# A change to a kernel

A Trainium2 kernel in raw Bass. Each change is traced through the code before it is run; then its result is given, and at the end why.

## The inputs

From the reference program:

~~~python
kernel_name = 'mk_gnn_preln_d2_gnn_r8_7c22e3'
_drawn_inputs = setup_inputs
def setup_inputs(seed: int=0):
    np.random.seed(seed)
    _w = jnp.asarray
    def _rec_inputs():
        import jax
        import jax.numpy as jnp
        _gk = jax.random.key(seed)
        x = -6.415e-05 + 1 * jax.random.normal(jax.random.fold_in(_gk, 1), (6250, 512), jnp.float32)
        _s = jax.random.randint(jax.random.fold_in(_gk, 2), (50000,), 0, 6250, jnp.int32)
        _d = jax.random.randint(jax.random.fold_in(_gk, 3), (50000,), 0, 6250, jnp.int32)
        _loop = jnp.arange(6250, dtype=jnp.int32)
        src = jnp.concatenate([_s, _d, _loop])
        dst = jnp.concatenate([_d, _s, _loop])
        _o = jnp.argsort(dst, stable=True)
        src = src[_o]
        dst = dst[_o]
        edge_weight = jax.random.uniform(jax.random.fold_in(_gk, 13), (106250,), jnp.float32, 0.0, 0.999994)
        return (x, src, dst, edge_weight)
    x, src, dst, edge_weight = _rec_inputs()
    def _L0_gnn_setup():
        import jax, jax.numpy as jnp
        import numpy as np
        N_NODES = 2500
        N_EDGES = 20000
        N_IN = 512
        N_OUT = 512
        key = jax.random.key(seed)
        k1, k2, k3, k4, k5 = jax.random.split(key, 5)
        x = jax.random.normal(k1, (N_NODES, N_IN), dtype=jnp.float32)
        vals = jax.random.uniform(k2, (N_EDGES,), dtype=jnp.float32)
        bound = 1.0 / np.sqrt(N_IN)
        weight = jax.random.uniform(k3, (N_OUT, N_IN), minval=-bound, maxval=bound, dtype=jnp.float32)
        row = jax.random.randint(k4, (N_EDGES,), 0, N_NODES, dtype=jnp.int32)
        col = jax.random.randint(k5, (N_EDGES,), 0, N_NODES, dtype=jnp.int32)
        return {'x': x, 'vals': vals, 'weight': weight, 'row': row, 'col': col}
    _L0_gnn_all = _L0_gnn_setup()
    _L0_gnn_in = {k: v for k, v in _L0_gnn_all.items() if k in ('weight',)}
    del _L0_gnn_all
    def _L1_gnn_setup():
        import jax, jax.numpy as jnp
        import numpy as np
        N_NODES = 6250
        D_IN = 512
        D_OUT = 512
        N_EDGES = 50000
        key = jax.random.key(seed)
        k1, k2, k3, k4 = jax.random.split(key, 4)
        features = jax.random.normal(k1, (N_NODES, D_IN), dtype=jnp.float32)
        limit = float(np.sqrt(6.0 / (D_IN + D_OUT)))
        weight = jax.random.uniform(k2, (D_IN, D_OUT), dtype=jnp.float32, minval=-limit, maxval=limit)
        edge_index = jax.random.randint(k3, (2, N_EDGES), 0, N_NODES, dtype=jnp.int64)
        edge_vals = jax.random.uniform(k4, (N_EDGES,), dtype=jnp.float32)
        return {'features': features, 'weight': weight, 'edge_vals': edge_vals, 'edge_index': edge_index}
    _L1_gnn_all = _L1_gnn_setup()
    _L1_gnn_in = {k: v for k, v in _L1_gnn_all.items() if k in ('weight',)}
    del _L1_gnn_all
    return {'x': x, 'src': src, 'dst': dst, 'edge_weight': edge_weight, 'L0_gnn_weight': _L0_gnn_in['weight'], 'L1_gnn_weight': _L1_gnn_in['weight']}
def setup_inputs(seed=0):
    import zlib
    import numpy as np
    out = dict(_drawn_inputs(seed))
    spreads = {}
    factors = {}
    for name, (base, spread) in spreads.items():
        noise = np.random.default_rng([zlib.crc32(name.encode()), seed]).standard_normal(out[name].shape)
        drawn = base * np.exp(spread * noise) if base else spread * noise
        out[name] = jnp.asarray(drawn.astype(out[name].dtype))
    for name, factor in factors.items():
        out[name] = (out[name] * factor).astype(out[name].dtype)
    return out
~~~

## The kernel

This version passes the check below. Parts that the changes do not touch are left out, as marked.

~~~python
from contextlib import ExitStack
import concourse.bass as bass
from concourse import mybir
from concourse.alu_op_type import AluOpType as ALU
F32 = mybir.dt.float32
F16 = mybir.dt.float16
I32 = mybir.dt.int32
ACT = mybir.ActivationFunctionType
AX = mybir.AxisListType
DVE = mybir.EngineType.DVE
P = 128
NODES = 6250
D = 512
KB = D // P
EDGES = 106250
EPS = 1e-5
TILES = -(-NODES // P)
LAST = NODES - (TILES - 1) * P
EP = 125
EC = EDGES // EP
BC = 50
BLOCKS = EC // BC
GC = 10
GROUPS = BC // GC
BT = 3
SLOT_GROUP = (0, 2, 3)
UNIT_LOG = 2
UNIT = 1 << UNIT_LOG
REC = 2
UCOLS = -(-(-(-(EP * BC) // UNIT) + TILES) // P)
COLS = UCOLS * UNIT
BLOCK_UNITS = UCOLS * P
CHUNK_UNITS_LOG = 7 - UNIT_LOG
CHUNK_UNITS = 1 << CHUNK_UNITS_LOG
MAX_UNITS = (EDGES + (UNIT - 1) * BLOCKS * TILES) // UNIT
U = 12
H = U // 2
CHUNKS = -(-((MAX_UNITS + TILES * (CHUNK_UNITS - 1)) // CHUNK_UNITS) // U) * U
PASSES = CHUNKS // U
SPAN = 18
USE_AT = 11
PART_AT = (3, 5, 8, 10)
BODY = 2 * SPAN
BODIES = CHUNKS // BODY - 1
SPREAD_CHUNKS = BODIES * BODY + U
TCHUNKS = -(-CHUNKS // P) * P
SPILL = CHUNKS * CHUNK_UNITS
OH = BC * TILES
ZW = OH // 2
ZR = 5
UROW = UNIT * REC
TABLE_ROWS = 3 * ZW * P // UROW
TW = TILES + 1
MASKS = 6
assert BT * (BLOCKS - 1) == TILES - 1 and EP * EC == EDGES and BLOCKS * BC == EC and GROUPS * GC == BC
assert BODY % U == 0 and 3 * H == SPAN and 2 * BODIES + 1 == TILES and SPREAD_CHUNKS <= CHUNKS
assert OH % 2 == 0 and ZW % ZR == 0 and SPILL + BLOCKS * BLOCK_UNITS <= TABLE_ROWS
assert EP * BC + TILES * (UNIT - 1) <= BLOCK_UNITS * UNIT and TCHUNKS * CHUNK_UNITS <= TABLE_ROWS
def build_gnn(nc, x, src, dst, edge_weight, w0, w1, out):
    with ExitStack() as ctx:
        def sb(name, shape, dt):
            return ctx.enter_context(nc.sbuf_tensor(name, shape, dt))
        def bcast(ap, axis, n):
            shape = list(ap.shape)
            shape.insert(axis, n)
            return ap.unsqueeze(axis).to_broadcast(shape)
        def sem(name):
            return ctx.enter_context(nc.semaphore(name))
        table = nc.dram_tensor("sorted_units", [TABLE_ROWS, UROW], F32).ap()
        support = [nc.dram_tensor(f"support{n}", [NODES, D], F32).ap() for n in range(2)]
        x1_dram = nc.dram_tensor("x1", [NODES, D], F32).ap()
        chunk_tile_dram = nc.dram_tensor("chunk_tile", [1, TCHUNKS], I32).ap()
        acc = sb("acc", [P, TILES * D], F32)
        onehot = acc[0:EP, 0:BLOCKS * OH // 2].bitcast(F16)
        row_ring = sb("row_ring", [P, U * D], F32)
        rows = [row_ring[:, j * D:(j + 1) * D] for j in range(U)]
        carved = [0]
        def carve(partitions, shape, dt):
            size = 1
            for n in shape:
                size *= n
            at, carved[0] = carved[0], carved[0] + size
            assert carved[0] <= U * D
            ap = row_ring[0:partitions, at:at + size]
            if dt != F32:
                ap = ap.bitcast(dt)
            if len(shape) == 2:
                ap = ap.rearrange("p (a b) -> p a b", a=shape[0])
            if len(shape) == 3:
                ap = ap.rearrange("p (a b c) -> p a b c", a=shape[0], b=shape[1])
            return ap
        work = sb("work", [P, 2 * GC * (P + COLS + REC * COLS)], F32)
        unit_mask = [work[:, u * BLOCKS * TILES:(u + 1) * BLOCKS * TILES].rearrange("p (b t) -> p b t", b=BLOCKS)
                     for u in range(MASKS)]
        sel = work[:, 0:U * P].rearrange("p (j m) -> p j m", j=U)
        perm_row = [work[0:EP, h * GC * P:(h + 1) * GC * P].rearrange("p (k m) -> p k m", k=GC)
                    for h in range(2)]
# ... lines 98 to 154 left out
        spill = sb("spill", [P, BLOCKS], F32)
        before = sb("before", [EP, EP], F16)
        pick = sb("pick", [EP, 2 * P - 1], F16)
        col_before = sb("col_before", [P, BC], F16)
# ... lines 159 to 171 left out
        bank = [ctx.enter_context(nc.psum_tensor(f"bank{i}", [P, D], F32)) for i in range(8)]
# ... lines 173 to 225 left out
        class Layer:
            def __init__(self, n):
                self.n = n
                self.index_staged = sem(f"index_staged{n}")
                self.gathered = [sem(f"gathered{n}_{j}") for j in range(U)]
                self.sel_ready = sem(f"sel_ready{n}")
                self.summed = sem(f"summed{n}")
                self.added = sem(f"added{n}")
        dense = [Dense(0), Dense(1)]
# ... lines 235 to 239 left out
        FILLS = 12
        CONSTANTS = 16
        def wait_alone(eng, signal, value):
            if isinstance(value, int):
                eng.wait_ge(signal, value)
            else:
                value = eng.to_reg(value)
                eng.wait_ge(filled, FILLS)
                eng.wait_ge(signal, value)
# ... lines 249 to 264 left out
        def spans(eng, body):
            body(0)
            body(1)
            with eng.Fori(2, BODIES) as it:
                body(it)
        def rows_of(t):
            return LAST if isinstance(t, int) and t == TILES - 1 else P
        def tile_rows(dram, t, n):
            if isinstance(t, int):
                return dram[t * P:t * P + n, :]
            return dram[bass.ds(t * P, n), :]
        def tile_acc(t, n):
            if isinstance(t, int):
                return acc[0:n, t * D:(t + 1) * D]
            return acc[0:n, bass.ds(t * D, D)]
        @block.sync
        def _(sp):
# ... lines 282 to 290 left out
            def load_tiles(d, source, ring):
                def load(t, j, n):
                    if not isinstance(t, int) or t >= ring:
                        wait_alone(sp, d.hid_ready, t - (ring - 1))
                        if d.n == 1:
                            wait_alone(sp, d.x1_stored[j], (t - j) * 4)
                    sp.dma_start(xin[j][0:n, :], tile_rows(source, t, n)).then_inc(d.x_loaded[j], 16)
                return load
            def store_x1(t, j, n):
                d = dense[1]
                wait_alone(sp, d.x1_ready, t + 1)
                sp.dma_start(tile_rows(x1_dram, t, n), xin[j][0:n, :]).then_inc(d.x1_stored[j], 16)
# ... lines 303 to 320 left out
            def spread():
                d = dense[1]
                def tiles_in_turn(load, store):
                    load(0, 0, 0)
                    load(1, 1, 0)
                    with sp.Fori(0, BODIES - 1) as it:
                        for j in range(2):
                            store(it * 2 + j, j)
                            load(it * 2 + (j + 2), j, it + 1)
                    store(TILES - 3, 0)
                    load(TILES - 1, 0, BODIES)
                    store(TILES - 2, 1)
                    store(TILES - 1, 0)
                def load_x(t, j, uses):
                    if not isinstance(uses, int) or uses:
                        wait_alone(sp, d.hid_ready, t - 1)
                        wait_alone(sp, d.x1_stored[j], uses * 16)
                    sp.dma_start(xin[j][0:rows_of(t), :], tile_rows(x, t, rows_of(t))).then_inc(d.x_loaded[j], 16)
                def store_x1(t, j):
                    wait_alone(sp, d.x1_ready, t + 1)
                    sp.dma_start(tile_rows(x1_dram, t, rows_of(t)), xin[j][0:rows_of(t), :])\
                        .then_inc(d.x1_stored[j], 16)
                tiles_in_turn(load_x, store_x1)
                sp.wait_ge(d.hid_ready, TILES)
                for j in range(2):
                    sp.wait_ge(d.x1_stored[j], 16 * (BODIES + 1 - j))
                def load_x1(t, j, uses):
                    if not isinstance(uses, int) or uses:
                        wait_alone(sp, fin_stored[j], uses * 16)
                    sp.dma_start(xin[j][0:rows_of(t), :], tile_rows(x1_dram, t, rows_of(t)))\
                        .then_inc(fin_loaded[j], 16)
                def store_out(t, j):
                    wait_alone(sp, fin_ready, t + 1)
                    sp.dma_start(tile_rows(out, t, rows_of(t)), xin[j][0:rows_of(t), :]).then_inc(fin_stored[j], 16)
                tiles_in_turn(load_x1, store_out)
                for j in range(2):
                    sp.wait_ge(fin_stored[j], 16 * (BODIES + 1 - j))
            def general():
                load = load_tiles(dense[1], x, 4)
                def load_and_store(t, j, n):
                    load(t, j, n)
                    store_x1(t, j, n)
                load(0, 0, P)
                load(1, 1, P)
                def step(t, j):
                    load(t + 2, (j + 2) % 4, P)
                    store_x1(t, j, P)
                for t in range(4):
                    step(t, t)
                with sp.Fori(1, TILES // 4 - 1) as it:
                    for j in range(4):
                        step(it * 4 + j, j)
                for t in range(TILES - 5, TILES - 3):
                    step(t, t % 4)
                load(TILES - 1, 0, LAST)
                for t in range(TILES - 3, TILES - 1):
                    store_x1(t, t % 4, P)
                store_x1(TILES - 1, 0, LAST)
                sp.wait_ge(dense[1].hid_ready, TILES)
                for j in range(4):
                    sp.wait_ge(dense[1].x1_stored[j], 16 * ((TILES - 1 - j) // 4 + 1))
                def load_x1(t, j, n):
                    if not isinstance(t, int) or t >= 4:
                        wait_alone(sp, fin_stored[j], (t - j) * 4)
                    sp.dma_start(xin[j][0:n, :], tile_rows(x1_dram, t, n)).then_inc(fin_loaded[j], 16)
                tiles_of(load_x1)(sp)
            two_forms(sp, spread, general)
        @block.gpsimd
        def _(pool):
            g = nc.gpsimd
            for buf, value in ((before, 1.0), (pick, 0.0), (col_before, 1.0), (ones16, 1.0), (tile_before, 1.0),
                               (tile_after_neg, -1.0), (tile_chunks, float(CHUNK_UNITS)), (tile_same, 0.0),
                               (ident, 0.0), (zeros, 0.0), (eps, EPS)):
# ... lines 394 to 400 left out
            g.iota(spill[:], pattern=[[BLOCK_UNITS, BLOCKS]], base=SPILL, channel_multiplier=0,
                   allow_small_or_imprecise_dtypes=True).then_inc(constants, 1)
            g.iota(chunk_limit[:], pattern=[[SPAN, TILES]], base=SPAN + USE_AT + 1, channel_multiplier=0,
                   allow_small_or_imprecise_dtypes=True).then_inc(constants, 1)
            pool.wait_ge(filled, FILLS)
            for buf in (before, tile_before, tile_after_neg, tile_chunks, col_before):
                g.affine_select(out=buf[:], in_=buf[:], compare_op=ALU.is_ge, fill=0.0, base=-1,
                                pattern=[[1, buf.shape[1]]], channel_multiplier=-1).then_inc(constants, 1)
            for buf in (tile_same, ident):
                g.affine_select(out=buf[:], in_=buf[:], compare_op=ALU.not_equal, fill=1.0, base=0,
                                pattern=[[1, buf.shape[1]]], channel_multiplier=-1).then_inc(constants, 1)
            g.affine_select(out=pick[:], in_=pick[:], compare_op=ALU.not_equal, fill=1.0, base=-(P - 1),
                            pattern=[[1, 2 * P - 1]], channel_multiplier=0).then_inc(constants, 1)
            pool.wait_ge(constants, 12)
            g.memset(col_before[64:65, :], float(UNIT)).then_inc(constants, 1)
            g.memset(chunk_limit[:, TILES - 1:TILES], float(SPREAD_CHUNKS)).then_inc(constants, 1)
            g.memset(tile_after_neg[:, TILES:TW], 0.0).then_inc(constants, 1)
            g.memset(tile_chunks[:, TILES:TW], 0.0).then_inc(constants, 1)
            pool.wait_ge(constants, CONSTANTS)
            def scatter(b, h):
                wait_alone(pool, units_out, b * 2 + 2)
                for u in range(UCOLS):
                    g.indirect_dma_start(
                        table, bass.IndirectOffsetOnAxis(ap=dest_now[h][:, u:u + 1], axis=0),
                        unit_out[h][:, u * UNIT:(u + 1) * UNIT, :].rearrange("p r v -> p (r v)"), None).then_inc(scattered[h], 16)
            def zero_onehot(b):
                wait_alone(pool, ranked_done, b * GROUPS + GROUPS)
                if isinstance(b, int):
                    g.tensor_copy(acc[:, b * ZW:(b + 1) * ZW].rearrange("p (z w) -> p z w", z=ZR), zeros_wide).then_inc(onehot_zeroed, 1)
                else:
                    g.tensor_copy(acc[:, bass.ds(b * ZW, ZW)].rearrange("p (z w) -> p z w", z=ZR), zeros_wide).then_inc(onehot_zeroed, 1)
            pool.wait_ge(table_zeroed, 48)
            g.memset(acc[:, BLOCKS * ZW:TILES * D], 0.0).then_inc(onehot_zeroed, 1)
            with pool.Fori(0, BLOCKS // 2) as it:
                for h in range(2):
                    zero_onehot(it * 2 + h)
                    scatter(it * 2 + h, h)
            zero_onehot(BLOCKS - 1)
            scatter(BLOCKS - 1, 0)
            def gather_loop(ly, passes):
                def gather(j):
                    g.indirect_dma_start(rows[j][:], None, support[ly.n],
                                         bass.IndirectOffsetOnAxis(ap=staged_index[:, j:j + 1], axis=0))\
                        .then_inc(ly.gathered[j], 16)
                for j in range(2):
                    pool.wait_ge(dense[ly.n].sup_stored[j], 16 * ((TILES - j + 1) // 2))
                for h in range(2):
                    pool.wait_ge(ly.index_staged, h + 1)
                    for j in range(h * H, h * H + H):
                        gather(j)
                with pool.Fori(1, passes) as it:
                    for h in range(2):
                        wait_alone(pool, ly.index_staged, it * 2 + (h + 1))
                        for j in range(h * H, h * H + H):
                            gather(j)
            def zero_acc(t, j, n):
                wait_alone(pool, dense[1].x1_ready, t + 1)
                g.tensor_copy(tile_acc(t, P).rearrange("p (z w) -> p z w", z=KB), bcast(zeros[:, 0:P], 1, KB)).then_inc(acc_zeroed, 1)
            def spread():
                gather_loop(layer[0], SPREAD_CHUNKS // U)
                gather_loop(layer[1], SPREAD_CHUNKS // U)
            def general():
                gather_loop(layer[0], PASSES)
                tiles_of(zero_acc)(pool)
                gather_loop(layer[1], PASSES)
            two_forms(pool, spread, general)
        @block.tensor
        def _(pe):
            mm = nc.tensor.matmul
            pe.wait_ge(constants, CONSTANTS)
            def count_block(b, bank_no, slot):
                pe.wait_ge(onehot_ready, b + 1)
                cols = bank[bank_no][:, bass.ds(slot * TW, TILES)]
                oh = onehot[:, bass.ds(b * OH, OH)].rearrange("p (k t) -> p k t", k=BC)
                for k in range(BC):
                    last = mm(cols, pick[:, P - 1 - k:2 * P - 1 - k], oh[:, k, :], start=(k == 0), stop=(k == BC - 1))
                last.then_inc(counted, 1)
            with pe.Fori(0, 10) as b:
                count_block(b, 0, b)
            with pe.Fori(10, BLOCKS) as b:
                count_block(b, 1, b - 10)
            pe.wait_ge(col_count_ready, 2)
            for b in range(BLOCKS):
                mm(bank[2][0:TILES, b:b + 1], col_count[:, b, 0:TILES], ones16[:], start=True, stop=True)\
                    .then_inc(tile_counts, 1)
            pe.wait_ge(unit_steps, 7)
            for b in range(BLOCKS):
                o = (b % 10) * TW
                mm(bank[3 + b // 10][:, o:o + TW], units_f[:, b:b + 1].to_broadcast([TILES, P]), tile_before[:],
                   start=True, stop=True).then_inc(starts_ready, 1)
            for b in range(BLOCKS):
                o = (b % 10) * TW
                at = bank[5 + b // 10][:, o:o + TW]
                mm(at, units_f[:, b:b + 1].to_broadcast([TILES, P]), tile_after_neg[:], start=True, stop=False)
# ... lines 495 to 510 left out
            def turn_tile(d, t, j, n):
                pe.wait_ge(d.hid_ready, t + 1)
                if not isinstance(t, int) or t >= 2:
                    pe.wait_ge(d.hidt_ready, t - 1)
                for q in range(KB):
                    last = nc.tensor.transpose(bank[j % 2][:, q * P:q * P + n], hid[j % 2][0:n, q * P:(q + 1) * P],
                                               ident[0:n, 0:n])
                last.then_inc(d.turned, 1)
            def product_part(d, t, j, n, q):
                if q == 0:
                    pe.wait_ge(d.hidt_ready, t + 1)
                    if not isinstance(t, int) or t >= 2:
                        pe.wait_ge(d.sup_ready, t - 1)
                part = mm(bank[2 + j % 2][0:n, :], hidt[j % 2][:, q * P:q * P + n], wt[d.n][:, q, :],
                          start=(q == 0), stop=(q == KB - 1))
                if q == KB - 1:
                    part.then_inc(d.product, 1)
            def product(d, t, j, n):
                for q in range(KB):
                    product_part(d, t, j, n, q)
            def dense_phase(d):
                turn_tile(d, 0, 0, P)
                def step(t, j):
                    turn_tile(d, t + 1, (j + 1) % 4, P)
                    product(d, t, j, P)
                for t in range(4):
                    step(t, t)
                with pe.Fori(1, TILES // 4 - 1) as it:
                    for j in range(4):
                        step(it * 4 + j, j)
                for t in range(TILES - 5, TILES - 2):
                    step(t, t % 4)
                turn_tile(d, TILES - 1, 0, LAST)
                product(d, TILES - 2, 3, P)
                product(d, TILES - 1, 0, LAST)
            def rank(b, h, gr):
# ... lines 547 to 550 left out
                at = bank[4 + no]
                mm(at[0:EP, 0:GC * TILES], before[:], onehot[:, bass.ds(group * GC * TILES, GC * TILES)],
                   start=True, stop=False)
                for i in range(GC):
# ... lines 555 to 559 left out
            def permute(b, h, gr):
                if gr == 0 and (not isinstance(b, int) or b >= 2):
                    pe.wait_ge(units_out, b * 2 - 2)
                no = (GROUPS * h + gr) % 2
                pe.wait_ge(perm_ready, b * GROUPS + (gr + 1))
                for i in range(GC):
                    last = mm(bank[6 + h][:, 0:REC * COLS], perm_row[no][:, i, :],
                              perm_val[no][:, i, :, :].rearrange("p v c -> p (v c)"),
                              start=(gr == 0 and i == 0), stop=(gr == GROUPS - 1 and i == GC - 1))
                last.then_inc(permuted, 1)
            def slot(t, j2):
                if not isinstance(t, int) or t < TILES:
                    turn_tile(dense[0], t, j2, P if not isinstance(t, int) or t < TILES - 1 else LAST)
                if not isinstance(t, int) or t >= 1:
                    product(dense[0], t - 1, 1 - j2, LAST if isinstance(t, int) and t == TILES else P)
            def sort_step(b, h, first=False, last=False):
                for gr in range(GROUPS):
                    if gr < GROUPS - 1 and not last:
                        rank(b, h, gr + 1)
                    if gr == GROUPS - 1 and not last and not (isinstance(b, int) and b == BLOCKS - 1):
                        rank(b + 1, 1 - h, 0)
                    for i in range(BT):
                        if SLOT_GROUP[i] == gr and not last and not (isinstance(b, int) and b * BT + i > TILES):
                            slot(b * BT + i, (h + i) % 2)
                    if not first:
                        permute(b - 1, 1 - h, gr)
            rank(0, 0, 0)
            sort_step(0, 0, first=True)
            sort_step(1, 1)
            with pe.Fori(1, BLOCKS // 2 - 1) as it:
                sort_step(it * 2, 0)
                sort_step(it * 2 + 1, 1)
            sort_step(BLOCKS - 3, 0)
            sort_step(BLOCKS - 2, 1)
            sort_step(BLOCKS - 1, 0)
            sort_step(BLOCKS, 1, last=True)
            pe.wait_ge(rows_loaded, 16 * (TCHUNKS // P))
            for half in range(TCHUNKS // P // 4):
                for v in range(REC):
                    for i in range(4):
                        rec = chunk_rows[4 * half + i].rearrange("c (m v) -> c v m", v=REC)[:, v, :]
                        last = nc.tensor.transpose(bank[2 * half + v][:, i * P:(i + 1) * P], rec, ident[:])
                    last.then_inc(rows_turned, 1)
            def chunk(ly, c, j, uses):
                pe.wait_ge(ly.sel_ready, c + 1)
                pe.wait_ge(ly.gathered[j], uses * 16 + 16)
                if not isinstance(c, int) or c >= 4:
                    pe.wait_ge(ly.added, c - 3)
                mm(bank[4 + j % 4][:], sel[:, j, :], rows[j][:], start=True, stop=True).then_inc(ly.summed, 1)
            def spread():
                def layer_spread(ly, d):
                    def body(it):
                        for k in range(2):
                            t = it * 2 + (k - 2)
                            dense_too = d is not None and (not isinstance(it, int) or t >= 0)
                            if dense_too:
                                turn_tile(d, t, k, P)
                            for i in range(SPAN):
                                at = k * SPAN + i
                                chunk(ly, it * BODY + at, at % U, it * (BODY // U) + at // U)
                                if dense_too and i in PART_AT:
                                    product_part(d, t, k, P, PART_AT.index(i))
                    spans(pe, body)
                    if d is not None:
                        turn_tile(d, TILES - 3, 0, P)
                    for j in range(U):
                        chunk(ly, BODIES * BODY + j, j, BODIES * (BODY // U))
                        if d is not None and j in PART_AT:
                            product_part(d, TILES - 3, 0, P, PART_AT.index(j))
                    if d is not None:
                        turn_tile(d, TILES - 2, 1, P)
                        turn_tile(d, TILES - 1, 0, LAST)
                        product(d, TILES - 2, 1, P)
                        product(d, TILES - 1, 0, LAST)
                layer_spread(layer[0], dense[1])
                layer_spread(layer[1], None)
            def general():
                def layer_loop(ly):
                    for j in range(U):
                        chunk(ly, j, j, 0)
                    with pe.Fori(1, PASSES) as it:
                        for j in range(U):
                            chunk(ly, it * U + j, j, it)
                layer_loop(layer[0])
                dense_phase(dense[1])
                layer_loop(layer[1])
            two_forms(pe, spread, general)
        @block.vector
        def _(dve):
            v = nc.vector
            dve.wait_ge(edges_loaded, 48)
            v.tensor_scalar(edge_loc[:], edge_src[:], P - 1, None, ALU.bitwise_and).then_inc(prep, 1)
            dve.wait_ge(prep, 1)
            v.scalar_tensor_tensor(out=edge_dst[:], in0=edge_dst[:], scalar=7, in1=edge_loc[:],
                                   op0=ALU.logical_shift_left, op1=ALU.bitwise_or).then_inc(prep, 1)
            dve.wait_ge(prep, 2)
            v.tensor_scalar(edge_loc[:], edge_src[:], 7, None, ALU.logical_shift_right).then_inc(prep, 1)
            dve.wait_ge(prep, 3)
            v.tensor_copy(edge_tile, edge_loc[:]).then_inc(prep, 1)
            v.tensor_copy(edge_pack, edge_dst[:]).then_inc(prep, 1)
            dve.wait_ge(prep, 5)
            dve.wait_ge(constants, CONSTANTS)
            with dve.Fori(0, BLOCKS) as b:
                v.tensor_tensor(onehot[:, bass.ds(b * OH, OH)].rearrange("p (k t) -> p k t", k=BC),
                                bcast(edge_tile[:, bass.ds(b * BC, BC)], 2, TILES),
                                bcast(iota[0:EP, 0:TILES], 1, BC), ALU.is_equal).then_inc(onehot_ready, 1)
            dve.wait_ge(tile_counts, BLOCKS)
            steps = iter(range(1, 100))
            def counted_step(ins):
                n = next(steps)
                ins.then_inc(unit_steps, 1)
                dve.wait_ge(unit_steps, n)
            counted_step(v.tensor_scalar(units_i[:], bank[2][0:TILES, 0:BLOCKS], float(UNIT - 1), None, ALU.add))
            counted_step(v.tensor_scalar(units_i[:], units_i[:], UNIT_LOG, None, ALU.logical_shift_right))
            counted_step(v.tensor_copy(units_f[:], units_i[:]))
            counted_step(v.tensor_tensor_scan(units_to[:], units_f[:], zeros[0:TILES, 0:BLOCKS], 0.0,
                                              ALU.add, ALU.add))
            v.tensor_scalar(chunks_i[:], units_to[:, BLOCKS - 1:BLOCKS], float(CHUNK_UNITS - 1), None, ALU.add)\
                .then_inc(unit_steps, 1)
            next(steps)
            counted_step(v.tensor_tensor(units_before[:], units_to[:], units_f[:], ALU.subtract))
            v.tensor_scalar(chunks_i[:], chunks_i[:], CHUNK_UNITS_LOG, None, ALU.logical_shift_right).then_inc(prep, 1)
            dve.wait_ge(prep, 6)
            counted_step(v.tensor_copy(chunks_f[:], chunks_i[:]))
            dve.wait_ge(starts_copied, 6)
            def dest_step(n, ins):
                ins.then_inc(dest_steps, 1)
                dve.wait_ge(dest_steps, n)
            uid = bcast(unit_id[:], 1, BLOCKS)
            dest_step(1, v.tensor_tensor(shift_step[:], unit_shift[:, :, 1:TW], unit_shift[:, :, 0:TILES],
                                         ALU.subtract))
            for first in range(0, UCOLS, MASKS):
                some = range(first, min(first + MASKS, UCOLS))
                if first:
                    dve.wait_ge(unit_dest_done, first)
                for u in some:
                    v.scalar_tensor_tensor(out=unit_mask[u - first], in0=unit_start[:, :, 1:TW],
                                           scalar=unit_id[:, u:u + 1], in1=shift_step[:],
                                           op0=ALU.is_le, op1=ALU.mult).then_inc(unit_masked, 1)
                for u in some:
                    dve.wait_ge(unit_masked, u + 1)
                    v.tensor_reduce(unit_dest[:, :, u], unit_mask[u - first], AX.X, ALU.add)\
                        .then_inc(unit_dest_done, 1)
            dve.wait_ge(unit_dest_done, UCOLS)
# ... lines 704 to 708 left out
            dest_step(5, v.tensor_reduce(chunk_tile_f[:], chunk_mask[:, :, 0:TILES - 1], AX.X, ALU.add))
            dest_step(6, v.tensor_scalar(chunk_tile_i[:], chunk_tile_f[:], float(D), None, ALU.mult))
            v.tensor_tensor(tile_late[:], chunk_start[0:1, :], chunk_limit[:], ALU.is_gt).then_inc(late_steps, 1)
            dve.wait_ge(late_steps, 1)
# ... lines 713 to 724 left out
            def scales(d, t, j, n):
                dve.wait_ge(d.std_ready, t + 1)
                v.reciprocal(rstd[0:n, j, :], std[0:n, j, :]).then_inc(d.rstd_ready, 1)
                dve.wait_ge(d.rstd_ready, t + 1)
                v.tensor_scalar(nmr[0:n, j, :], mv[0:n, j, 0:1], rstd[0:n, j, :], -1.0, ALU.mult, ALU.mult)\
                    .then_inc(d.norm_ready, 1)
            def copy_turned(d, t, j, n):
                dve.wait_ge(d.turned, t + 1)
                if not isinstance(t, int) or t >= 2:
                    dve.wait_ge(d.product, t - 1)
                v.tensor_copy(hidt[j % 2][:].rearrange("p (q m) -> p q m", q=KB)[:, :, 0:n],
                              bank[j % 2][:].rearrange("p (q m) -> p q m", q=KB)[:, :, 0:n])\
                    .then_inc(d.hidt_ready, 1)
            def dense_phase(d):
                def norm(t, j, n, use):
                    statistics(d, t, j, n, use)
                    scales(d, t, j, n)
                def step(t, j, it):
                    norm(t + 1, (j + 1) % 4, P, it + (j + 1) // 4)
                    copy_turned(d, t, j, P)
                norm(0, 0, P, 0)
                for t in range(4):
                    step(t, t, 0)
                with dve.Fori(1, TILES // 4 - 1) as it:
                    for j in range(4):
                        step(it * 4 + j, j, it)
                for t in range(TILES - 5, TILES - 2):
                    step(t, t % 4, t // 4)
                norm(TILES - 1, 0, LAST, (TILES - 1) // 4)
                copy_turned(d, TILES - 2, 3, P)
                copy_turned(d, TILES - 1, 0, LAST)
# ... lines 756 to 794 left out
            def slot(t, i):
                if not isinstance(t, int) or t + 1 < TILES:
                    scales(dense[0], t + 1, (i + 1) % BT, LAST if isinstance(t, int) and t + 1 == TILES - 1 else P)
                if isinstance(t, int) and t + 2 < TILES:
                    statistics(dense[0], t + 2, (i + 2) % BT, LAST if t + 2 == TILES - 1 else P, (t + 2) // BT)
            def sort_step(b, h, first=False, last=False):
                for gr in range(GROUPS):
                    for i in range(BT):
                        if SLOT_GROUP[i] == gr and not last:
                            slot(b * BT + i, i)
                            if not isinstance(b, int):
                                statistics(dense[0], b * BT + (i + 2), (i + 2) % BT, P, b + (i + 2) // BT)
                    if not last:
                        rank(b, h, gr)
                    if not first:
                        operands(b - 1, 1 - h, gr)
                if not last:
# ... lines 812 to 814 left out
            statistics(dense[0], 1, 1, P, 0)
            sort_step(0, 0, first=True)
            sort_step(1, 1)
            with dve.Fori(1, BLOCKS // 2 - 1) as it:
# ... lines 819 to 824 left out
            for half in range(TCHUNKS // P // 4):
# ... lines 826 to 828 left out
                dve.wait_ge(table_steps, 2 * half + 1)
                v.tensor_scalar(row_index[:, s], pack_i, 7, None, ALU.logical_shift_right).then_inc(table_ready, 1)
                v.tensor_scalar(loc_i, pack_i, P - 1, None, ALU.bitwise_and).then_inc(table_steps, 1)
                dve.wait_ge(table_steps, 2 * half + 2)
                v.tensor_copy(local_row[:, s], loc_i).then_inc(table_ready, 1)
# ... lines 834 to 836 left out
            def select(ly, c, j):
                if not isinstance(c, int) or c >= U:
                    dve.wait_ge(ly.summed, c - (U - 1))
                v.tensor_scalar(sel[:, j, :], iota[:], local_row[:, bass.ds(c, 1)], weight[:, bass.ds(c, 1)],
                                ALU.is_equal, ALU.mult).then_inc(ly.sel_ready, 1)
            def add(ly, c, j, where):
                dve.wait_ge(ly.summed, c + 1)
                if not isinstance(c, int) or c >= 1:
                    dve.wait_ge(ly.added, c)
                at = acc[:, bass.ds(where, D)]
                v.tensor_tensor(at, bank[4 + j % 4][:], at, ALU.add).then_inc(ly.added, 1)
            def places_of(first):
                _, where = nc.values_load_multi_w_load_instructions(
                    chunk_tile[0:1, bass.ds(first, U)], engines=[DVE], min_val=0, max_val=(TILES - 1) * D,
                    skip_runtime_bounds_check_because="a count of at most TILES - 1 comparisons, times D")
                return where
            def finish(t, j, n, uses):
                dve.wait_ge(fin_loaded[j], uses * 16 + 16)
                v.scalar_tensor_tensor(out=xin[j][0:n, :], in0=tile_acc(t, n), scalar=0.0, in1=xin[j][0:n, :],
                                       op0=ALU.max, op1=ALU.add).then_inc(fin_ready, 1)
            def spread():
                def layer_spread(ly, use, use_more):
                    def body(it):
                        for at in range(BODY):
                            k, i = at // SPAN, at % SPAN
                            if at % U == 0:
                                where = places_of(it * BODY + at)
                            add(ly, it * BODY + at, at % U, where[at % U])
                            select(ly, it * BODY + (at + U), at % U)
                            t = it * 2 + (k - 1)
                            if isinstance(it, int) and t < 0:
                                continue
                            if i == USE_AT:
                                dve.wait_ge(ly.added, it * BODY + (at + 1))
                                use(t, 1 - k, it + (k - 1))
                            if i == USE_AT + 2:
                                use_more(t, 1 - k)
                    for j in range(U):
                        select(ly, j, j)
                    spans(dve, body)
                    where = places_of(BODIES * BODY)
                    for j in range(U):
                        add(ly, BODIES * BODY + j, j, where[j])
                    dve.wait_ge(ly.added, SPREAD_CHUNKS)
                    use(TILES - 2, 1, BODIES - 1)
                    use(TILES - 1, 0, BODIES)
                    use_more(TILES - 2, 1)
                    use_more(TILES - 1, 0)
                d = dense[1]
                layer_spread(layer[0], lambda t, j, uses: statistics(d, t, j, rows_of(t), uses),
                             lambda t, j: scales(d, t, j, rows_of(t)))
                dve.wait_ge(acc_zeroed, TILES)
                layer_spread(layer[1], lambda t, j, uses: finish(t, j, rows_of(t), uses), lambda t, j: None)
            def general():
                def layer_loop(ly):
                    def one(it):
                        where = places_of(it * U)
                        for j in range(U):
                            add(ly, it * U + j, j, where[j])
                            select(ly, it * U + (U + j), j)
                    for j in range(U):
                        select(ly, j, j)
                    one(0)
                    with dve.Fori(1, PASSES - 1) as it:
                        one(it)
                    where = places_of((PASSES - 1) * U)
                    for j in range(U):
                        add(ly, (PASSES - 1) * U + j, j, where[j])
                    dve.wait_ge(ly.added, CHUNKS)
                layer_loop(layer[0])
                dense_phase(dense[1])
                dve.wait_ge(acc_zeroed, TILES)
                layer_loop(layer[1])
                for t in range(4):
                    finish(t, t, P, 0)
                with dve.Fori(1, TILES // 4) as it:
                    for j in range(4):
                        finish(it * 4 + j, j, P, it)
                finish(TILES - 1, 0, LAST, TILES // 4)
            two_forms(dve, spread, general)
        @block.scalar
        def _(act):
# ... lines 919 to 938 left out
            for kb in range(KB):
                act.wait_ge(w0t_ready, KB * (kb + 1))
                a.copy(wt[0][:, kb, :], bank[0][:]).then_inc(w0_copied, 1)
            def root(d, t, j, n):
                act.wait_ge(d.mv_ready, t + 1)
                a.activation(std[0:n, j, :], mv[0:n, j, 1:2], ACT.Sqrt, bias=eps[0:n, :]).then_inc(d.std_ready, 1)
            def hidden(d, t, j, j2, n):
                act.wait_ge(d.norm_ready, t + 1)
                if not isinstance(t, int) or t >= 2:
                    act.wait_ge(d.turned, t - 1)
                a.activation(hid[j2][0:n, :], xin[j][0:n, :], ACT.Relu, bias=nmr[0:n, j, :],
                             scale=rstd[0:n, j, :]).then_inc(d.hid_ready, 1)
            def copy_turned(d, t, j2, n):
                act.wait_ge(d.turned, t + 1)
                if not isinstance(t, int) or t >= 2:
                    act.wait_ge(d.product, t - 1)
                a.copy(hidt[j2][:].rearrange("p (q m) -> p q m", q=KB)[:, :, 0:n],
                       bank[j2][:].rearrange("p (q m) -> p q m", q=KB)[:, :, 0:n]).then_inc(d.hidt_ready, 1)
            def store(d, t, j2, n):
                act.wait_ge(d.product, t + 1)
                if not isinstance(t, int):
                    act.wait_ge(d.sup_stored[j2], (t - j2) * 8)
                elif t >= 2:
                    act.wait_ge(d.sup_stored[j2], (t - j2) * 8)
                a.copy(sup[j2][0:n, :], bank[2 + j2][0:n, :]).then_inc(d.sup_ready, 1)
                act.wait_ge(d.sup_ready, t + 1)
                act.dma_start(tile_rows(support[d.n], t, n), sup[j2][0:n, :]).then_inc(d.sup_stored[j2], 16)
            def dense_phase(d):
                def norm(t, j, n):
                    root(d, t, j, n)
                    hidden(d, t, j, j % 2, n)
                norm(0, 0, P)
                norm(1, 1, P)
                def step(t, j):
                    norm(t + 2, (j + 2) % 4, P)
                    store(d, t, j % 2, P)
                for t in range(4):
                    step(t, t)
                with act.Fori(1, TILES // 4 - 1) as it:
                    for j in range(4):
                        step(it * 4 + j, j)
                for t in range(TILES - 5, TILES - 3):
                    step(t, t % 4)
                norm(TILES - 1, 0, LAST)
                for t in range(TILES - 3, TILES - 1):
                    store(d, t, t % 2, P)
                store(d, TILES - 1, 0, LAST)
            def units(b, h):
                act.wait_ge(permuted, b * GROUPS + GROUPS)
# ... lines 988 to 991 left out
                a.copy(unit_out[h][:], bank[6 + h][:, 0:REC * COLS]
                       .rearrange("p (v c) -> p c v", v=REC)).then_inc(units_out, 1)
                a.copy(dest_now[h][:], unit_dest_i[:, bass.ds(b * UCOLS, UCOLS)]).then_inc(units_out, 1)
            def slot(t, i, j2):
                d, some = dense[0], not isinstance(t, int)
                if some or t + 1 < TILES:
                    hidden(d, t + 1, (i + 1) % BT, 1 - j2, LAST if not some and t + 1 == TILES - 1 else P)
                if some or t < TILES:
                    copy_turned(d, t, j2, LAST if not some and t == TILES - 1 else P)
                if some or t + 2 < TILES:
                    root(d, t + 2, (i + 2) % BT, LAST if not some and t + 2 == TILES - 1 else P)
                if some or t >= 1:
                    store(d, t - 1, 1 - j2, LAST if not some and t == TILES else P)
            def sort_step(b, h, first=False, last=False):
                for i in range(BT):
                    if not last and not (isinstance(b, int) and b * BT + i > TILES):
                        slot(b * BT + i, i, (h + i) % 2)
                    if i == 0 and not (isinstance(b, int) and b < 2):
                        units(b - 2, h)
                if last:
                    units(BLOCKS - 1, 0)
            act.wait_ge(w0t_ready, KB * KB)
            act.wait_ge(dest_steps, 6)
            root(dense[0], 0, 0, P)
            hidden(dense[0], 0, 0, 0, P)
            root(dense[0], 1, 1, P)
            sort_step(0, 0, first=True)
            sort_step(1, 1)
            with act.Fori(1, BLOCKS // 2 - 1) as it:
                sort_step(it * 2, 0)
                sort_step(it * 2 + 1, 1)
            sort_step(BLOCKS - 3, 0)
            sort_step(BLOCKS - 2, 1)
            sort_step(BLOCKS - 1, 0)
            sort_step(BLOCKS, 1, last=True)
            for half in range(TCHUNKS // P // 4):
                act.wait_ge(rows_turned, 2 * half + 2)
                a.copy(weight[:, half * D:(half + 1) * D], bank[2 * half + 1][:]).then_inc(table_ready, 1)
            act.wait_ge(table_ready, 6)
            def stage(ly, first, h):
                if not isinstance(first, int) or first >= U:
                    act.wait_ge(ly.summed, first - H)
                a.copy(staged_index[:, h * H:(h + 1) * H], row_index[:, bass.ds(first, H)]).then_inc(ly.index_staged, 1)
            def spread():
                d = dense[1]
                def zero_acc(t):
                    act.wait_ge(d.x1_ready, t + 1)
                    a.copy(tile_acc(t, P).rearrange("p (z w) -> p z w", z=KB), bcast(zeros[:, 0:P], 1, KB))\
                        .then_inc(acc_zeroed, 1)
                def layer_spread(ly, with_tiles):
                    def body(it):
                        for k in range(2):
                            t = it * 2 + (k - 1)
                            now = with_tiles and (not isinstance(it, int) or t >= 0)
                            before = with_tiles and (not isinstance(it, int) or t >= 1)
                            if before:
                                copy_turned(d, t - 1, k, P)
                            stage(ly, it * BODY + (k * SPAN + U), k)
                            stage(ly, it * BODY + (k * SPAN + U + H), 1 - k)
                            if now:
                                root(d, t, 1 - k, P)
                                zero_acc(t)
                            if before:
                                store(d, t - 1, k, P)
                            if now:
                                hidden(d, t, 1 - k, 1 - k, P)
                            stage(ly, it * BODY + (k * SPAN + 2 * U), k)
                    stage(ly, 0, 0)
                    stage(ly, H, 1)
                    spans(act, body)
                    if with_tiles:
                        copy_turned(d, TILES - 3, 0, P)
                        store(d, TILES - 3, 0, P)
                        for t in range(TILES - 2, TILES):
                            root(d, t, t % 2, rows_of(t))
                        for t in range(TILES - 2, TILES):
                            hidden(d, t, t % 2, t % 2, rows_of(t))
                        for t in range(TILES - 2, TILES):
                            copy_turned(d, t, t % 2, rows_of(t))
                            zero_acc(t)
                        for t in range(TILES - 2, TILES):
                            store(d, t, t % 2, rows_of(t))
                layer_spread(layer[0], True)
                layer_spread(layer[1], False)
            def general():
                def stage_indices(ly):
                    stage(ly, 0, 0)
                    stage(ly, H, 1)
                    with act.Fori(1, PASSES) as it:
                        for h in range(2):
                            stage(ly, it * U + h * H, h)
                stage_indices(layer[0])
                dense_phase(dense[1])
                stage_indices(layer[1])
                def store_out(t, j, n):
                    act.wait_ge(fin_ready, t + 1)
                    act.dma_start(tile_rows(out, t, n), xin[j][0:n, :]).then_inc(fin_stored[j], 16)
                tiles_of(store_out)(act)
                for j in range(4):
                    act.wait_ge(fin_stored[j], 16 * ((TILES - 1 - j) // 4 + 1))
            two_forms(act, spread, general)
def kernel(x, src, dst, edge_weight, L0_gnn_weight, L1_gnn_weight):
    import numpy as np
    import concourse.bacc as bacc
    from concourse.bass_utils import run_bass_kernel_spmd as run
    nc = bacc.Bacc("TRN2", target_bir_lowering=False, num_devices=1)
    arrays = {"x": x, "src": src, "dst": dst, "edge_weight": edge_weight, "w0": L0_gnn_weight, "w1": L1_gnn_weight}
    arrays = {f"in_{k}": np.ascontiguousarray(a) for k, a in arrays.items()}
    args = [nc.dram_tensor(k, a.shape, mybir.dt.from_np(a.dtype), kind="ExternalInput").ap()
            for k, a in arrays.items()]
    out = nc.dram_tensor("out_0", (NODES, D), F32, kind="ExternalOutput").ap()
    build_gnn(nc, *args, out)
    return run(nc, [arrays], core_ids=[0]).results[0]["out_0"]
~~~

## The check

Each version is built for the chip and then run in the instruction-level simulator with its race detector on. The run must end, and the outputs must be finite and agree with the reference within bounds. A version can fail by a data race, a semaphore race, a deadlock, NaN or inf, wrong values, a read of memory that it has not written, or a refusal by the build. The simulator fills memory that was never written with NaN and refuses most reads of bytes that still belong to an earlier tile.

## Change 1, to the kernel above

~~~diff
--- before.py
+++ after.py
@@ -34,12 +34,14 @@
 CHUNK_UNITS = 1 << CHUNK_UNITS_LOG
 MAX_UNITS = (EDGES + (UNIT - 1) * BLOCKS * TILES) // UNIT
 U = 12
-H = U // 2
+H = 3
+PARTS = U // H
 CHUNKS = -(-((MAX_UNITS + TILES * (CHUNK_UNITS - 1)) // CHUNK_UNITS) // U) * U
 PASSES = CHUNKS // U
 SPAN = 18
 USE_AT = 11
-PART_AT = (3, 5, 8, 10)
+PART_AT = (2, 6, 9, 13)
+TAIL_PART_AT = (2, 5, 8, 11)
 BODY = 2 * SPAN
 BODIES = CHUNKS // BODY - 1
 SPREAD_CHUNKS = BODIES * BODY + U
@@ -53,7 +55,7 @@
 TW = TILES + 1
 MASKS = 6
 assert BT * (BLOCKS - 1) == TILES - 1 and EP * EC == EDGES and BLOCKS * BC == EC and GROUPS * GC == BC
-assert BODY % U == 0 and 3 * H == SPAN and 2 * BODIES + 1 == TILES and SPREAD_CHUNKS <= CHUNKS
+assert BODY % U == 0 and SPAN == 6 * H and PARTS == 4 and 2 * BODIES + 1 == TILES and SPREAD_CHUNKS <= CHUNKS
 assert OH % 2 == 0 and ZW % ZR == 0 and SPILL + BLOCKS * BLOCK_UNITS <= TABLE_ROWS
 assert EP * BC + TILES * (UNIT - 1) <= BLOCK_UNITS * UNIT and TCHUNKS * CHUNK_UNITS <= TABLE_ROWS
 def build_gnn(nc, x, src, dst, edge_weight, w0, w1, out):
@@ -444,13 +446,13 @@
                         .then_inc(ly.gathered[j], 16)
                 for j in range(2):
                     pool.wait_ge(dense[ly.n].sup_stored[j], 16 * ((TILES - j + 1) // 2))
-                for h in range(2):
+                for h in range(PARTS):
                     pool.wait_ge(ly.index_staged, h + 1)
                     for j in range(h * H, h * H + H):
                         gather(j)
                 with pool.Fori(1, passes) as it:
-                    for h in range(2):
-                        wait_alone(pool, ly.index_staged, it * 2 + (h + 1))
+                    for h in range(PARTS):
+                        wait_alone(pool, ly.index_staged, it * PARTS + (h + 1))
                         for j in range(h * H, h * H + H):
                             gather(j)
             def zero_acc(t, j, n):
@@ -624,8 +626,8 @@
                         turn_tile(d, TILES - 3, 0, P)
                     for j in range(U):
                         chunk(ly, BODIES * BODY + j, j, BODIES * (BODY // U))
-                        if d is not None and j in PART_AT:
-                            product_part(d, TILES - 3, 0, P, PART_AT.index(j))
+                        if d is not None and j in TAIL_PART_AT:
+                            product_part(d, TILES - 3, 0, P, TAIL_PART_AT.index(j))
                     if d is not None:
                         turn_tile(d, TILES - 2, 1, P)
                         turn_tile(d, TILES - 1, 0, LAST)
@@ -1030,7 +1032,7 @@
             act.wait_ge(table_ready, 6)
             def stage(ly, first, h):
                 if not isinstance(first, int) or first >= U:
-                    act.wait_ge(ly.summed, first - H)
+                    act.wait_ge(ly.summed, first + (H - U))
                 a.copy(staged_index[:, h * H:(h + 1) * H], row_index[:, bass.ds(first, H)]).then_inc(ly.index_staged, 1)
             def spread():
                 d = dense[1]
@@ -1046,18 +1048,16 @@
                             before = with_tiles and (not isinstance(it, int) or t >= 1)
                             if before:
                                 copy_turned(d, t - 1, k, P)
-                            stage(ly, it * BODY + (k * SPAN + U), k)
-                            stage(ly, it * BODY + (k * SPAN + U + H), 1 - k)
-                            if now:
-                                root(d, t, 1 - k, P)
-                                zero_acc(t)
-                            if before:
-                                store(d, t - 1, k, P)
-                            if now:
-                                hidden(d, t, 1 - k, 1 - k, P)
-                            stage(ly, it * BODY + (k * SPAN + 2 * U), k)
-                    stage(ly, 0, 0)
-                    stage(ly, H, 1)
+                            for m in range(6):
+                                if m == 4 and now:
+                                    root(d, t, 1 - k, P)
+                                    zero_acc(t)
+                                    hidden(d, t, 1 - k, 1 - k, P)
+                                if m == 5 and before:
+                                    store(d, t - 1, k, P)
+                                stage(ly, it * BODY + (k * SPAN + U + m * H), (2 * k + m) % PARTS)
+                    for h in range(PARTS):
+                        stage(ly, h * H, h)
                     spans(act, body)
                     if with_tiles:
                         copy_turned(d, TILES - 3, 0, P)
@@ -1075,10 +1075,10 @@
                 layer_spread(layer[1], False)
             def general():
                 def stage_indices(ly):
-                    stage(ly, 0, 0)
-                    stage(ly, H, 1)
+                    for h in range(PARTS):
+                        stage(ly, h * H, h)
                     with act.Fori(1, PASSES) as it:
-                        for h in range(2):
+                        for h in range(PARTS):
                             stage(ly, it * U + h * H, h)
                 stage_indices(layer[0])
                 dense_phase(dense[1])
~~~

### Trace

1. Hunks in order.
 - Constants: `H` goes from 6 to 3, `PARTS` = 4 is new, `PART_AT` becomes (2, 6, 9, 13), and `TAIL_PART_AT` = (2, 5, 8, 11) is new.
 - Assert: the new form is `SPAN == 6 * H and PARTS == 4`.
 - Pool `gather_loop`: four groups of three gathers a pass, waiting on `index_staged`.
 - PE tail: `TAIL_PART_AT` replaces `PART_AT`; bank 2 and `product` are touched.
 - ACT `stage`: the wait on `summed` becomes `first + (H - U)`.
 - ACT spread body: six stages a span; root, zero_acc and hidden run before m = 4, and store before m = 5.
 - ACT general: four stages a pass.

2. Constants. TILES = 49, LAST = 106, BLOCKS = 17. MAX_UNITS = (106250 + 2499)//4 = 27187; (27187 + 1519)//32 = 897, so CHUNKS = 900 and PASSES = 75. BODY = 36, BODIES = 24, SPREAD_CHUNKS = 876, TCHUNKS = 1024. The assert holds: 18 = 6·3, 12//3 = 4, 2·24 + 1 = 49. No buffer in the printed lines is sized by `H`. The allocation of `staged_index` is in left-out lines; both versions index its columns 0 to 11.

3. Does each stage fill the slot that Pool reads next? `first = it*36 + k*18 + 12 + 3m`, and the slot is `(2 * k + m) % PARTS`. Span 0: firsts 12, 15, 18, 21, 24, 27 go to slots 0, 1, 2, 3, 0, 1. Span 1: 30, 33, ..., 45 go to 2, 3, 0, 1, 2, 3. In each case first % 12 / 3 equals the slot: 30 % 12 = 6 gives 2, and 45 % 12 = 9 gives 3. Since 36 is a multiple of 12, later trips repeat this. The last first is 23·36 + 18 + 27 = 873, covering 873..875. Stages total 4 + 24·12 = 292. Pool's last wait in 73 passes is 72·4 + 4 = 292. In general the total is 4 + 74·4 = 300, against 74·4 + 4 = 300. The largest `row_index` column is 899, below 1024.

4. Is the looser wait `first + (H - U)` enough? It is `first - 9`. At first = 12 it requires summed >= 3, so chunks 0, 1, 2 are done, the users of `staged_index` columns 0..2 and `rows[0..2]`. At first = 30 it requires 21, so chunks 18..20, the users of slots 6..8. At first = 873 it requires 864, so 861..863, slots 9..11. Each such matmul waited on `pe.wait_ge(ly.gathered[j], uses * 16 + 16)`, a full count, so the gather that read the index column has landed and the rows have been read. Pool's `wait_alone(pool, ly.index_staged, it * PARTS + (h + 1))` carries that order to the next gather into the same rows. No overwrite is left open.

5. Could an `index_staged` or `gathered` wait be met by another increment? Only ACT's copies raise `index_staged`, by one and in queue order; the Trainium skill's PSUM page states that ScalarE's queue is strict FIFO. `gathered[j]` belongs to one slot, and its next gather comes only after the matmul that consumed the previous count. Two gathers never share a `gathered` semaphore in flight.

6. Hidden now precedes store, and root sits after four stages. Can the engines wait in a circle? Let base = 18s for span s, with s = 2it + k.
 - PE: `turn_tile(s-2)`, chunks base..base+2, part 0, through chunk 6, part 1, through chunk 9, part 2, through chunk 13, part 3 with `product`, then chunks 14..17.
 - ACT: `copy_turned(s-2)`, stages with waits base + 3, 6, 9, 12, then `root(s-1)`, `zero_acc(s-1)`, `hidden(s-1)`, a stage waiting base + 15, `store(s-2)`, and a stage waiting base + 18.
 - DVE: after add 11 comes `statistics(s-1)`; after add 13 comes `scales(s-1)`.

7. Follow that circle at s = 10, base 180. PE's turn of tile 8 needs hid_ready 9, from hidden(8) in ACT span 9. Part 0 needs hidt_ready 9, from the copy at the head of ACT span 10, which needs that turn. Its other wait, sup_ready >= 7, is met by store(6) in ACT span 8. The copy's `product >= 7` covers tiles 0..6, done by PE span 8. Before span 10, ACT staged through chunk 9·18 + 29 = 191; its stages m = 0..3 here extend that to 203. So chunks 180..193 need nothing behind root. Statistics needs 192 added, and the chunks through 191 were staged. Root then runs, `scales` gets std_ready after chunk 193 is added, and hidden(9) gets norm_ready.

8. Does store, now last, hold back PE? store(8) wants product 9, raised after chunk 193, which does not depend on stage m = 4 or m = 5. Those stages bring in 204..209, first needed in span 11 at i = 6 (base 198). PE's turn(9) at the head of span 11 needs hidden(9), which comes before the m = 4 stage. Hidden itself waits `d.turned >= 8`, tiles 0..7, turned in span 9. Nothing closes a circle. `zero_acc` waits x1_ready >= t + 1; the line raising it is in left-out statistics, but the change keeps zero_acc after root.

9. First trips. Span 0 has t = -1, so stages only, with waits 3 to 18. Span 1 has t = 0: root(0), zero_acc, hidden(0), no copy or store. DVE skips it = 0, k = 0, and runs statistics(0) in span 1. Span 2 has PE t = 0 and ACT copy_turned(0). All three agree. With layer 1, `now` and `before` are False and only the stages run.

10. Was 13 in `PART_AT` a trap for the tail, where j stops at 11? `TAIL_PART_AT` has four entries at or below 11, so all four parts run and part 3 raises `product` to 47. ACT's tail copies turned tile 46 before store(46). The gathers for chunks 864..875 come from stages that end in span 47. In the spans all four positions are below 18.

11. PSUM. Parts accumulate in bank 2 + k, with `start` on q = 0 alone, while chunks use banks 4 to 7 and turns 0 and 1. No other `first_mm` falls in that bank between parts. The store's read of bank 2 + j2 follows `product`, and the next write of that bank waits `d.sup_ready >= t - 1`. No engines share a bank unordered.

12. Layer 1's first stages carry no `summed` wait. ACT reaches them after store(48), waiting product 49, which PE raises after every layer 0 chunk; so layer 0's index reads are over. In general, dense_phase stands between them with the same effect.

13. Build side: a three-column int copy is the same instruction, narrower, and `first + (H - U)` adds a negative constant as `it * 2 + (k - 2)` does. The ACT and Pool loops hold more register-valued waits; allocation is not visible in the printed lines.

14. Weighing. The riskiest new access is the gather into `rows[h*3..h*3+2]` after a stage gated at first - 9; `pe.wait_ge(ly.gathered[j], uses * 16 + 16)` followed by `ly.summed` closes it exactly. Slot rotation, counts and the reordered ACT span also close. A pass is expected; the remaining doubt lies in unseen lines that might use `H`, and in registers.

Verdict before the run: it passes the check (chance of passing: 88 in 100).

### Result

The version passed the check.

## Why change 1 passed

A near version deadlocked:

~~~text
DeadlockException: Deadlock detected!
simulate(): machine quiescent with 17 timeline(s) still parked — deadlock:
  core 0 I-11422: parked on SemWait { wait: SyncWait { sync_type: semaphore, id: 174, ant_name: Some("product1"), wait_mode: sem_ge_imm, wait_value: Some(47), wait_reg: None }, receive_overhead_ns: 4 }
  core 0 I-212: parked on SemWait { wait: SyncWait { sync_type: semaphore, id: 171, ant_name: Some("hid_ready1"), wait_mode: sem_ge_imm, wait_value: Some(49), wait_reg: None }, receive_overhead_ns: 0 }
[cut]
~~~

From that version to this one:

~~~diff
--- before.py
+++ after.py
@@ -42,4 +42,5 @@
 USE_AT = 11
 PART_AT = (2, 6, 9, 13)
+TAIL_PART_AT = (2, 5, 8, 11)
 BODY = 2 * SPAN
 BODIES = CHUNKS // BODY - 1
@@ -626,6 +627,6 @@
                     for j in range(U):
                         chunk(ly, BODIES * BODY + j, j, BODIES * (BODY // U))
-                        if d is not None and j in PART_AT:
-                            product_part(d, TILES - 3, 0, P, PART_AT.index(j))
+                        if d is not None and j in TAIL_PART_AT:
+                            product_part(d, TILES - 3, 0, P, TAIL_PART_AT.index(j))
                     if d is not None:
                         turn_tile(d, TILES - 2, 1, P)
~~~

The rule comes from the code: a tile's product is signalled only by its fourth part, `if q == KB - 1: part.then_inc(d.product, 1)`. Widening `PART_AT` to (2, 6, 9, 13) spreads the parts over an 18-chunk span, but the tail loop `for j in range(U)` reaches only j = 11. In the passing kernel (3, 5, 8, 10) fitted both loops. Here `TAIL_PART_AT = (2, 5, 8, 11)` keeps all four parts of tile 46 in the tail.

The near version tested `j in PART_AT` there, so the part at 13 was never issued. `product` stopped at 46, the count for tiles 0..45. ACT's `store(d, TILES - 3, 0, P)` waits for t + 1 = 47, which is the parked wait on `product1`. The ACT queue then never reaches `hidden` for tiles 47 and 48, so `hid_ready` stays at 47. The parked wait for 49 is likely SP's `sp.wait_ge(d.hid_ready, TILES)`, since PE would stop at 48 first. The message does not name the engines.

The index ring holds too. A stage waits for `first + (H - U)`, first - 9, exactly the chunks that last used its three slots, and each of those matmuls waited for its gather's full count.

The trace in hindsight. The forecast was right. Step 10 decided it: it asked whether 13 was a trap for a loop that ends at 11 and closed it with `TAIL_PART_AT`, the very lines by which the near version differs. Steps 3, 4 and 6 to 8 close the index ring and the moved `hidden` and `store`; their numbers recount correctly. Step 2 touched the left-out allocation of `staged_index`, and step 8 leaned on left-out `statistics` for `x1_ready`. Step 14's doubts, unseen uses of `H` and register allocation, are settled for this build and simulator run; a chip run is not run.

To carry over. When a position table spreads fixed parts of work over a loop, check that every shorter loop sharing the table, such as a tail, still reaches its largest position, because the last part carries the completion increment.
